# Two chunks of the shared feed-forward moved ahead of the expert tiles, in-place residual sums, and the tile-table round trip moved to the sync queue

A Trainium2 kernel in raw Bass, reviewed for correctness before it was run.

## The reference

~~~python
import numpy as np
import jax
import jax.numpy as jnp
def _softmax(x, axis=-1):
    return jax.nn.softmax(x, axis=axis)
def _gelu(x):
    return jax.nn.gelu(x, approximate=True)
def _silu(x):
    return jax.nn.silu(x)
def _sigmoid(x):
    return jax.nn.sigmoid(x)
def _layernorm(x, axis=-1, eps=1e-05):
    m = jnp.mean(x, axis=axis, keepdims=True)
    v = jnp.var(x, axis=axis, keepdims=True)
    return (x - m) / jnp.sqrt(v + eps)
def _scatter_add(tgt, idx, src, axis=0):
    return tgt.at[idx].add(src)
def _segment_sum(src, seg, n):
    return jax.ops.segment_sum(src, seg, n)
kernel_name = 'mk_flamingo_gated_d1_seqx_r8_08fc00'
def setup_inputs(seed: int=0):
    np.random.seed(seed)
    _w = jnp.asarray
    def _rec_inputs():
        import jax
        import jax.numpy as jnp
        _rk = jax.random.key(seed)
        x = 7.22e-05 + 1 * jax.random.normal(jax.random.fold_in(_rk, 1), (64, 128, 128), jnp.float32)
        _lenS = 128 - jax.random.randint(jax.random.fold_in(_rk, 7), (64,), 0, max(1, 128 // 4) + 1, jnp.int32)
        _lenS2 = 77 - jax.random.randint(jax.random.fold_in(_rk, 8), (64,), 0, max(1, 77 // 4) + 1, jnp.int32)
        _ctx_768P = jax.random.normal(jax.random.fold_in(_rk, 11), (64, 16, 96), jnp.float32)
        _ctx_768c = jax.random.dirichlet(jax.random.fold_in(_rk, 511), 0.3 * jnp.ones((16,), jnp.float32), (64, 77))
        _ctx_768t = jnp.einsum('bsk,bkd->bsd', _ctx_768c, _ctx_768P)
        _ctx_768t = _ctx_768t * jax.lax.rsqrt(jnp.mean(jnp.square(_ctx_768t)) + 1e-12) * 0.953939
        ctx_768 = -0.000191848 + 0.999787 * (_ctx_768t + 0.3 * jax.random.normal(jax.random.fold_in(_rk, 611), (64, 77, 96), jnp.float32))
        _g = jax.random.normal(jax.random.fold_in(_rk, 9001), (2, 1), jnp.float32)
        _g = jnp.sign(_g) * jnp.maximum(jnp.abs(_g), 1.0) + (_g == 0) * 1.0
        g_xattn = _g[0]
        g_ffn = _g[1]
        return (x, ctx_768, g_xattn, g_ffn)
    x, ctx_768, g_xattn, g_ffn = _rec_inputs()
    def _L0_xattn_setup():
        import jax, jax.numpy as jnp
        import numpy as np
        NUM_HEADS = 16
        CLAMP = 10000.0
        key = jax.random.key(seed)
        ks = jax.random.split(key, 8)
        B, Nq, Nkv, Cq, Ckv = (4, 256, 256, 128, 96)
        s_q = 1.0 / np.sqrt(Cq)
        s_kv = 1.0 / np.sqrt(Ckv)
        return {'query': jax.random.normal(ks[0], (B, Nq, Cq), jnp.float32), 'key_value': jax.random.normal(ks[1], (B, Nkv, Ckv), jnp.float32), 'Wq': jax.random.normal(ks[2], (Cq, Cq), jnp.float32) * s_q, 'bq': jnp.zeros((Cq,), jnp.float32), 'Wk': jax.random.normal(ks[3], (Ckv, Cq), jnp.float32) * s_kv, 'bk': jnp.zeros((Cq,), jnp.float32), 'Wv': jax.random.normal(ks[4], (Ckv, Cq), jnp.float32) * s_kv, 'bv': jnp.zeros((Cq,), jnp.float32), 'Wo': jax.random.normal(ks[5], (Cq, Cq), jnp.float32) * s_q, 'bo': jnp.zeros((Cq,), jnp.float32)}
    _L0_xattn_all = _L0_xattn_setup()
    _L0_xattn_in = {k: v for k, v in _L0_xattn_all.items() if k in ('Wq', 'bq', 'Wk', 'bk', 'Wv', 'bv', 'Wo', 'bo')}
    del _L0_xattn_all
    def _L0_ffn_setup():
        import jax, jax.numpy as jnp
        import numpy as np
        TOPK = 4
        key = jax.random.key(seed)
        ks = jax.random.split(key, 9)
        B, T, D = (4, 256, 128)
        E, H = (32, 128)
        HS = H * TOPK
        s = lambda k, shape, fan: jax.random.normal(k, shape, dtype=jnp.float32) / np.sqrt(fan)
        return {'x': jax.random.normal(ks[0], (B, T, D), dtype=jnp.float32), 'router_w': s(ks[1], (E, D), D), 'router_bias': jnp.zeros((E,), dtype=jnp.float32), 'gate_w': s(ks[2], (E, H, D), D), 'up_w': s(ks[3], (E, H, D), D), 'down_w': s(ks[4], (E, D, H), H), 'sgate_w': s(ks[5], (HS, D), D), 'sup_w': s(ks[6], (HS, D), D), 'sdown_w': s(ks[7], (D, HS), HS)}
    _L0_ffn_all = _L0_ffn_setup()
    _L0_ffn_in = {k: v for k, v in _L0_ffn_all.items() if k in ('router_w', 'router_bias', 'gate_w', 'up_w', 'down_w', 'sgate_w', 'sup_w', 'sdown_w')}
    del _L0_ffn_all
    return {'x': x, 'ctx_768': ctx_768, 'g_xattn': g_xattn, 'g_ffn': g_ffn, 'L0_xattn_Wq': _L0_xattn_in['Wq'], 'L0_xattn_bq': _L0_xattn_in['bq'], 'L0_xattn_Wk': _L0_xattn_in['Wk'], 'L0_xattn_bk': _L0_xattn_in['bk'], 'L0_xattn_Wv': _L0_xattn_in['Wv'], 'L0_xattn_bv': _L0_xattn_in['bv'], 'L0_xattn_Wo': _L0_xattn_in['Wo'], 'L0_xattn_bo': _L0_xattn_in['bo'], 'L0_ffn_router_w': _L0_ffn_in['router_w'], 'L0_ffn_router_bias': _L0_ffn_in['router_bias'], 'L0_ffn_gate_w': _L0_ffn_in['gate_w'], 'L0_ffn_up_w': _L0_ffn_in['up_w'], 'L0_ffn_down_w': _L0_ffn_in['down_w'], 'L0_ffn_sgate_w': _L0_ffn_in['sgate_w'], 'L0_ffn_sup_w': _L0_ffn_in['sup_w'], 'L0_ffn_sdown_w': _L0_ffn_in['sdown_w']}
def reference(x, ctx_768, g_xattn, g_ffn, L0_xattn_Wq, L0_xattn_bq, L0_xattn_Wk, L0_xattn_bk, L0_xattn_Wv, L0_xattn_bv, L0_xattn_Wo, L0_xattn_bo, L0_ffn_router_w, L0_ffn_router_bias, L0_ffn_gate_w, L0_ffn_up_w, L0_ffn_down_w, L0_ffn_sgate_w, L0_ffn_sup_w, L0_ffn_sdown_w):
    import jax
    import jax.numpy as jnp
    def _L0_xattn_ref(query, key_value, Wq, bq, Wk, bk, Wv, bv, Wo, bo):
        import jax, jax.numpy as jnp
        import numpy as np
        NUM_HEADS = 16
        CLAMP = 10000.0
        B, Nq, Cq = query.shape
        Nkv = key_value.shape[1]
        H = NUM_HEADS
        D = Cq // H
        scale = D ** (-0.5)
        q = (query @ Wq + bq).reshape(B, Nq, H, D).transpose(0, 2, 1, 3)
        k = (key_value @ Wk + bk).reshape(B, Nkv, H, D).transpose(0, 2, 1, 3)
        v = (key_value @ Wv + bv).reshape(B, Nkv, H, D).transpose(0, 2, 1, 3)
        attn = jnp.einsum('bhqd,bhkd->bhqk', q, k) * scale
        attn = jnp.clip(attn, -CLAMP, CLAMP)
        attn = jax.nn.softmax(attn, axis=-1)
        attn = jnp.where(jnp.any(jnp.isnan(attn)), jnp.asarray(1.0 / Nkv, attn.dtype), attn)
        x = jnp.einsum('bhqk,bhkd->bqhd', attn, v).reshape(B, Nq, Cq)
        return x @ Wo + bo
    def _L0_ffn_ref(x, router_w, router_bias, gate_w, up_w, down_w, sgate_w, sup_w, sdown_w):
        import jax, jax.numpy as jnp
        import numpy as np
        TOPK = 4
        B, T, D = x.shape
        flat = x.reshape(B * T, D)
        logits = flat.astype(jnp.float32) @ router_w.T + router_bias
        scores = jax.nn.softmax(logits, axis=-1)
        topk_scores, topk_idx = jax.lax.top_k(scores, TOPK)
        topk_scores = topk_scores / jnp.clip(topk_scores.sum(axis=-1, keepdims=True), 1e-12, None)
        h = jax.nn.silu(jnp.einsum('nd,ehd->neh', flat, gate_w)) * jnp.einsum('nd,ehd->neh', flat, up_w)
        expert_out = jnp.einsum('neh,edh->ned', h, down_w)
        sel = jnp.take_along_axis(expert_out, topk_idx[:, :, None], axis=1)
        out = (sel * topk_scores.astype(flat.dtype)[:, :, None]).sum(axis=1)
        out = out + jax.nn.silu(flat @ sgate_w.T) * (flat @ sup_w.T) @ sdown_w.T
        return out.reshape(B, T, D)
    x = x + jnp.tanh(g_xattn[0]) * _L0_xattn_ref(_layernorm(x, axis=-1), ctx_768, L0_xattn_Wq, L0_xattn_bq, L0_xattn_Wk, L0_xattn_bk, L0_xattn_Wv, L0_xattn_bv, L0_xattn_Wo, L0_xattn_bo)
    x = x + jnp.tanh(g_ffn[0]) * _L0_ffn_ref(_layernorm(x, axis=-1), L0_ffn_router_w, L0_ffn_router_bias, L0_ffn_gate_w, L0_ffn_up_w, L0_ffn_down_w, L0_ffn_sgate_w, L0_ffn_sup_w, L0_ffn_sdown_w)
    return x
_drawn_inputs = setup_inputs
def setup_inputs(seed=0):
    import zlib
    import numpy as np
    out = dict(_drawn_inputs(seed))
    spreads = {'L0_xattn_bq': (0.0, 0.1),
     'L0_xattn_bk': (0.0, 0.1),
     'L0_xattn_bv': (0.0, 0.1),
     'L0_xattn_bo': (0.0, 0.1),
     'L0_ffn_router_bias': (0.0, 0.1)}
    factors = {}
    for name, (base, spread) in spreads.items():
        noise = np.random.default_rng([zlib.crc32(name.encode()), seed]).standard_normal(out[name].shape)
        drawn = base * np.exp(spread * noise) if base else spread * noise
        out[name] = jnp.asarray(drawn.astype(out[name].dtype))
    for name, factor in factors.items():
        out[name] = (out[name] * factor).astype(out[name].dtype)
    return out
~~~

## The kernel before

This version passed the check below.

Parts that the change does not touch are left out, as marked.

~~~python
from contextlib import ExitStack
import concourse.bass as bass
from concourse import mybir
F32 = mybir.dt.float32
BF16 = mybir.dt.bfloat16
U32 = mybir.dt.uint32
I32 = mybir.dt.int32
ALU = mybir.AluOpType
ACT = mybir.ActivationFunctionType
AX_X = mybir.AxisListType.X
B, T, D = 64, 128, 128
NKV, CKV = 77, 96
NH = 16
HD = D // NH
CLAMP = 10000.0
EPS = 1e-5
E, H = 32, 128
TOPK = 4
HS = 512
NS = HS // 128
TOKENS = B * T
CHUNKS = B // 4
ROW = D + 1
STRIDE = TOKENS + 128
DUMMY = E * STRIDE
XROWS = DUMMY + 128
TILES = 288
U3 = 8
TG = TILES // U3
TW = 2 * U3 + 2
PADS_SP = 20
NOWHERE = 1 << 20
C_ID, C_TRI, C_ONE, C_IOTA, C_EOFF, C_T, C_DEST, C_STEP, C_PADD, C_P, C_MASK, C_IND, C_END = (
    0, 128, 256, 384, 416, 448, 458, 462, 466, 467, 468, 472, 484)
W_Q, W_O, W_R, W_SG, W_SU, W_SD, W_END = 0, 128, 256, 288, 800, 1312, 1824
V_RB, V_BO, V_BQ, V_GX, V_GF, V_END = 0, 32, 160, 161, 162, 163
GH = 4
NG = NH // GH
GK = GH * NKV
CH = -(-GK // 128)
LASTCH = GK - 128 * (CH - 1)
FILLS = NG * CH // 4
GC = GH * HD + GH
GS = 4 * GC
PROBS = NG * GK + 128 * CH - GK
def build(nc, x, ctxT, wk, wv, wts, vecs, consts, gu, dn, out):
    x_rows = nc.dram_tensor("x_rows", (XROWS, ROW), F32).ap()
    y_rows = nc.dram_tensor("y_rows", (TOKENS * TOPK, D), F32).ap()
    tab_dram = nc.dram_tensor("tab_dram", (TG, TW), I32).ap()
    with ExitStack() as stack:
        def sb(name, shape, dt=F32):
            return stack.enter_context(nc.sbuf_tensor(name, shape, dt))
        def sem(name):
            return stack.enter_context(nc.semaphore(name))
# ... lines 55 to 62 left out
        w_dn = sb("w_dn", [128, E * D])
        x_all = sb("x_all", [128, B * D])
        x2T_all = sb("x2T_all", [128, TOKENS])
        gates = sb("gates", [128, B * TOPK])
        tg = sb("tg", [128, 2])
        eps = sb("eps", [128, 1])
        bq_s = sb("bq_s", [128, 1])
# ... lines 70 to 143 left out
        ps = stack.enter_context(nc.psum_tensor("ps", [128, 8, 512], F32))
# ... lines 145 to 155 left out
        S = {n: sem(n) for n in names.split()}
# ... lines 157 to 165 left out
        yld_in, out_sent = sems("yld_in"), sems("out_sent")
        sg_p, ssg_d, hs_d, sy_p, take_d, acc_d = (sem(n) for n in ("sg_p", "ssg_d", "hs_d", "sy_p", "take_d", "acc_d"))
        def need(eng, s, count):
            if not isinstance(count, int) or count > 0:
# ... lines 170 to 175 left out
        def pipeline(eng, step):
            for i in range(-2, 4):
                step(i, i % 2, lambda k, i=i: 0 <= i + k < B)
            with eng.Fori(1, B // 4 - 1) as j:
                for u in range(4):
                    step(4 * j + u, u % 2, lambda k: True)
            for i in range(B - 4, B + 3):
                step(i, i % 2, lambda k, i=i: 0 <= i + k < B)
        def upto(m, u, each, slots=2):
            return each * ((m - u) // slots) if isinstance(m, int) else each // slots * (m - u)
        def counts(eng, j, last=0, dma=False):
            per_body, each = (1, 16) if dma else (U3 // 4, 1)
            return [each * (per_body * j + k) if isinstance(j, int) else eng.snap(each * (per_body * j + k))
                    for k in range(last + 1)]
        def tile_done(eng, places, n, u):
            need(eng, places[u % len(places)], n[u // len(places) + 1])
        def numbers(eng, numbers_sb, at, n, top):
            return nc.values_load_multi_w_load_instructions(
                numbers_sb[0:1, bass.ds(at, n)], engines=[eng.engine], min_val=0, max_val=top,
                skip_runtime_bounds_check_because="the table is computed within its bounds")[1]
        block = stack.enter_context(nc.Block())
        @block.sync
        def _(sp):
            sp.dma_start(cst[:, :], consts).then_inc(s_cst, 16)
            sp.dma_start(vec[:, :], vecs).then_inc(s_vec, 16)
            xv = x.rearrange("b t d -> t b d")
            at = 0
            for q, n in enumerate((2, 14, 16, 32)):
                sp.dma_start(x_all[:, at * D:(at + n) * D].rearrange("p (b d) -> p b d", d=D),
                             xv[:, at:at + n, :]).then_inc(s_x[q], 16)
                at += n
                if q == 0:
                    sp.dma_start(wk_sb[:, :], wk).then_inc(s_wkv, 16)
                    sp.dma_start(wv_sb[:, :], wv).then_inc(s_wkv, 16)
                    for m in range(2):
                        sp.dma_start(ctx_sb[:, m, :], ctxT[:, m * NKV:(m + 1) * NKV]).then_inc(ctx_in[m], 16)
                    sp.dma_start(w[:, :], wts).then_inc(s_w, 16)
            def step(i, u, has):
                if has(2) and not (isinstance(i, int) and i < 0):
                    need(sp, kv_p, i + 1)
                    sp.dma_start(ctx_sb[:, u, :], ctxT[:, bass.ds((i + 2) * NKV, NKV)]).then_inc(ctx_in[u], 16)
            sp.dma_start(w_gu[:, :], gu).then_inc(s_moe, 16)
            sp.dma_start(w_dn[:, :], dn).then_inc(s_moe, 16)
            sp.wait_ge(s_pad, 3)
            sp.dma_start(x_rows[DUMMY:DUMMY + 128, :], pad[:, :]).then_inc(t_padded, 16)
            pipeline(sp, step)
            sp.wait_ge(t_basei, 1)
            with sp.Fori(0, PADS_SP // 4) as e:
                for first in numbers(sp, basei, 4 * e, 4, XROWS - 128):
                    sp.dma_start(x_rows[bass.ds(first, 128), :], pad[:, :]).then_inc(t_padded, 16)
            sp.wait_ge(t_load, 16)
            sp.wait_ge(t_padded, 16 * (PADS_SP + 1))
            sp.wait_ge(t_padded2, 16 * (E - PADS_SP))
            for u in range(2):
                sp.wait_ge(sent[u], 64 * (B // 2))
            def load_tiles(j):
                firsts = numbers(sp, tab_sb, j * TW, U3, XROWS - 128)
                n = counts(sp, j - 1, U3 // 4) if not isinstance(j, int) or j else [0] * U3
                for u in range(U3):
                    tile_done(sp, didx_d, n, u)
                    sp.dma_start(xin[:, u, :], x_rows[bass.ds(firsts[u], 128), :]).then_inc(xin_in[u], 16)
            load_tiles(0)
            with sp.Fori(1, TG) as j:
                load_tiles(j)
            for u in range(U3):
                sp.wait_ge(y_sent[u], 16 * TG)
            yv = y_rows.rearrange("(t p k) d -> p t (k d)", p=T, k=TOPK)
            outv = out.rearrange("b t d -> t b d")
            def load_y(c, v):
                need(sp, acc_d, 4 * TOPK * (c - 1))
                sp.dma_start(yld[:, v, :, :, :].rearrange("p q k d -> p q (k d)"),
                             yv[:, bass.ds(4 * c, 4), :]).then_inc(yld_in[v], 16)
            def store(c, v):
                need(sp, acc_d, 4 * TOPK * (c + 1))
                sp.dma_start(outv[:, bass.ds(4 * c, 4), :], acc[:, v, 0, :, :]).then_inc(out_sent[v], 16)
            for v in range(2):
                load_y(v, v)
            with sp.Fori(0, CHUNKS // 2 - 1) as j:
                for v in range(2):
                    store(2 * j + v, v)
                    load_y(2 * j + v + 2, v)
            for v in range(2):
                store(CHUNKS - 2 + v, v)
            for v in range(2):
                sp.wait_ge(out_sent[v], 16 * (CHUNKS // 2))
        @block.gpsimd
        def _(pool):
# ... lines 263 to 269 left out
            def step(i, u, has):
# ... lines 271 to 274 left out
                if has(0):
                    need_first(pool, xn_d, i + 1)
                    xi = x_all[:, bass.ds(i * D, D)]
                    nc.gpsimd.tensor_tensor(xi, xi, bias2[:, :], ALU.add).then_inc(xb_d, 1)
                if has(2):
                    m = i + 2
# ... lines 281 to 286 left out
                    nc.gpsimd.tensor_tensor(xn[:, u, :], xc[:, :], rs1[:, u:u + 1].broadcast_to([128, D]),
                                            ALU.mult).then_inc(xn_d, 1)
                if has(-3):
                    m, v = i - 3, o
# ... lines 291 to 295 left out
                    nc.gpsimd.tensor_tensor(dest[:, v, :], dest[:, 1 - v, :], cst[:, C_STEP:C_STEP + TOPK],
                                            ALU.add).then_inc(dest_d, 1)
                    for k in range(TOPK):
                        nc.gpsimd.indirect_dma_start(
# ... lines 300 to 318 left out
        def _(act):
            act.wait_ge(s_vec, 16)
            nc.scalar.activation(tg[:, :], vec[:, V_GX:V_GF + 1], ACT.Tanh).then_inc(s_tg, 1)
            nc.scalar.mul(bq_s[:, :], vec[:, V_BQ:V_BQ + 1], HD ** -0.5).then_inc(s_bq, 1)
            nc.scalar.preload_act_table_set("natural_log_exp_and_others")
# ... lines 324 to 326 left out
            def step(i, u, has):
# ... lines 328 to 392 left out
                    nc.scalar.copy(vt[0:LASTCH, o, CH - 1, :, 0:GH * HD],
                                   ps_f[0:LASTCH, (CH - 1) * D:CH * D].rearrange("p (g d) -> p g d", g=NG)
                                   ).then_inc(vt_d, 1)
                if has(-2):
                    need(act, x2T_p, i - 1)
                    need(act, lg_p, i - 2)
                    nc.scalar.copy(x2T[:, :], ps_b[:, 0:T]).then_inc(x2T_d, 1)
                    nc.scalar.copy(x2T_all[:, bass.ds((i - 2) * T, T)], ps_b[:, 0:T]).then_inc(x2Ta_d, 1)
                if has(0):
                    exp(1)
            pipeline(act, step)
            nc.scalar.preload_act_table(ACT.Silu)
            act.wait_ge(t_tab, 2)
            act.dma_start(tab_dram, tab[0:TG, :]).then_inc(t_store, 16)
            act.wait_ge(t_store, 16)
            act.dma_start(tab_sb[:, :], tab_dram.rearrange("(o n) k -> o (n k)", o=1)).then_inc(t_load, 16)
            def evac(n, u):
                tile_done(act, xT_p, n, u)
                nc.scalar.copy(xT[:, u % 2, :], bank[u % 2][:, 0:128]).then_inc(xT_d[u % 4], 1)
            def silu(n, u):
                tile_done(act, gu_p, n, u)
                nc.scalar.activation(sg[:, u % 2, :], bank[2 + u % 2][:, 0:H], ACT.Silu).then_inc(sg_d[u % 4], 1)
            def h_turned(n, u):
                tile_done(act, hT_p, n, u)
                nc.scalar.copy(hT[:, u % 2, :], bank[4 + u % 2][:, 0:128]).then_inc(hT_d[u % 4], 1)
            def body(j, first=False, last=False):
                n = counts(act, j, U3 // 4 + 1)
                for u in range(U3):
                    silu(n, u)
                    if not (first and u == 0):
                        h_turned(n, u - 1)
                    if not (last and u >= U3 - 2):
                        evac(n, u + 2)
            for u in range(2):
                evac(counts(act, 0, 1), u)
            body(0, first=True)
            with act.Fori(1, TG - 1) as j:
                body(j)
            body(TG - 1, last=True)
            h_turned(counts(act, TG - 1, U3 // 4), U3 - 1)
            def ssilu(n, u):
                need(act, sg_p, 2 * n + 1)
                need(act, hs_d, n - 1)
                nc.scalar.activation(ssg[:, u % 2, :], bank[u % 2][:, :], ACT.Silu).then_inc(ssg_d, 1)
            for n in range(4):
                ssilu(n, n)
            with act.Fori(1, B // 4) as j:
                for u in range(4):
                    ssilu(4 * j + u, u)
        @block.vector
        def _(dve):
            nc.vector.memset(prob[:, :, NG * GK:PROBS], 0.0).then_inc(s_zero, 1)
            nc.vector.memzero(vt[:, :, :, :, :]).then_inc(s_zero, 1)
            nc.vector.memzero(qT[:, :, :, :]).then_inc(s_zero, 1)
            nc.vector.memset(eps[:, :], EPS).then_inc(s_eps, 1)
            dve.wait_ge(s_cst, 16)
            nc.vector.tensor_copy(tri[:, :], cst[:, C_TRI:C_TRI + 128]).then_inc(s_tri, 1)
            nc.vector.tensor_copy(ones[:, :], cst[:, C_ONE:C_ONE + 128]).then_inc(s_tri, 1)
            nc.vector.tensor_copy(base[:, 0, :], cst[:, C_EOFF:C_EOFF + E]).then_inc(s_base0, 1)
# ... lines 452 to 458 left out
            dve.wait_ge(s_tg, 1)
            nc.vector.tensor_scalar(bias2[:, :], vec[:, V_BO:V_BO + D], tg[:, 0:1], None, ALU.mult).then_inc(s_b2g, 1)
            dve.wait_ge(s_base0, 1)
            mask = cst[:, C_MASK:C_MASK + GH].unsqueeze(1).unsqueeze(3).broadcast_to([128, 2, GH, NKV])
            def step(i, u, has):
# ... lines 464 to 474 left out
                if has(2):
                    m = i + 2
                    nc.vector.bn_stats(st1[:, u, :], x_all[:, bass.ds(m * D, D)]).then_inc(st1_d, 1)
                if has(-2):
                    need(dve, rden_d, i - 1)
                    need(dve, oT_p, i - 2)
                    nc.vector.tensor_tensor(
                        o_sb[:, :].rearrange("p (g a d) -> p g a d", a=GH, d=HD),
                        ov[:, :, 0:GH * HD].rearrange("p g (a d) -> p g a d", a=GH),
                        rden[:, :].rearrange("p (g a) -> p g a", a=GH).unsqueeze(3).broadcast_to([128, NG, GH, HD]),
                        ALU.mult).then_inc(on_d, 1)
                if has(2):
                    need(dve, xn_d, i + 1)
# ... lines 488 to 496 left out
                if has(1):
# ... lines 498 to 500 left out
                    nc.vector.tensor_tensor(
                        kvbd[:, o, :, :, :],
                        ps_f[:, 0:2 * NKV].rearrange("p (n k) -> p n k", n=2).unsqueeze(2).broadcast_to(
                            [128, 2, GH, NKV]), mask, ALU.mult).then_inc(kv_d, 1)
                if has(-3):
                    m = i - 3
                    need(dve, lg_p, m + 1)
                    nc.vector.tensor_tensor(lg[:, :], ps_b[:, 0:E], vec[:, V_RB:V_RB + E], ALU.add).then_inc(lg_d, 1)
                    need(dve, lg_d, m + 1)
                    need_first(dve, e4_d, m)
                    nc.vector.max(top[:, :], lg[:, :]).then_inc(top_d, 1)
                    need(dve, top_d, m + 1)
                    nc.vector.tensor_scalar(ntop[:, :], top[:, 0:1], -1.0, None, ALU.mult).then_inc(ntop_d, 1)
                    nc.vector.max_index(idx[:, :], top[:, :], lg[:, :]).then_inc(idx_d, 1)
                if has(0):
# ... lines 516 to 526 left out
                if has(0):
                    need(dve, mx_d, 2 * i + 2)
                    nc.vector.tensor_scalar(mxc[:, :], mx[:, :], -CLAMP, CLAMP, ALU.max, ALU.min).then_inc(mxc_d, 1)
                xi = x_all[:, bass.ds((i - 2) * D, D)] if has(-2) else None
                def difference(n):
                    nc.vector.scalar_tensor_tensor(
# ... lines 533 to 537 left out
                if has(-2):
                    need(dve, y_p, i - 1)
                    need(dve, xb_d, i - 1)
                    nc.vector.scalar_tensor_tensor(out=xi, in0=ps_b[:, 0:D], scalar=tg[:, 0:1], in1=xi,
                                                   op0=ALU.mult, op1=ALU.add).then_inc(x1_d, 1)
                if has(0):
                    need(dve, mxc_d, i + 1)
# ... lines 545 to 549 left out
                if has(-3):
                    m, v = i - 3, o
                    need(dve, pre_p, m + 1)
                    need(dve, base_d, m)
                    nc.vector.tensor_tensor(pos[:, :], ps_b[:, 0:E], base[:, v, :], ALU.add).then_inc(pos_d, 1)
                    nc.vector.tensor_tensor(base[:, 1 - v, :], ps_b[:, E:2 * E], base[:, v, :],
                                            ALU.add).then_inc(base_d, 1)
                if has(-2):
                    need_first(dve, st2_d, i - 1)
# ... lines 559 to 561 left out
                if has(-3):
                    m, v = i - 3, o
                    need(dve, pos_d, m + 1)
                    nc.vector.tensor_tensor(prod[:, :, :], onehot[:, :, :],
                                            pos[:, :].unsqueeze(1).broadcast_to([128, TOPK, E]),
                                            ALU.mult).then_inc(prod_d, 1)
                if has(-2):
                    m = i - 2
                    need(dve, rs2_d, m + 1)
                    need(dve, sent[u], upto(m, u, 64))
                    nc.vector.tensor_scalar(payload[:, u, :, 0:D], xi.unsqueeze(1).broadcast_to([128, TOPK, D]),
                                            mv2[:, 0:1], rs2[:, :], ALU.subtract, ALU.mult).then_inc(x2_d, 1)
                if has(-3):
                    m, v = i - 3, o
                    need(dve, prod_d, m + 1)
                    nc.vector.reduce_sum(slotf[:, :], prod[:, :, :], AX_X).then_inc(slotf_d, 1)
                    need(dve, e4_d, m + 1)
                    nc.vector.reciprocal(rse4[:, :], se4[:, :]).then_inc(rse_d, 1)
                    need(dve, slotf_d, m + 1)
                    nc.vector.tensor_copy(slot[:, v, :], slotf[:, :]).then_inc(slot_d, 1)
                    need(dve, rse_d, m + 1)
                    nc.vector.tensor_scalar(gates[:, bass.ds(m * TOPK, TOPK)], e4[:, :], rse4[:, :], tg[:, 1:2],
                                            ALU.mult, ALU.mult).then_inc(gate_d, 1)
            pipeline(dve, step)
            steps = [0]
            def link(ins):
                steps[0] += 1
                ins.then_inc(t_step, 1)
                dve.wait_ge(t_step, steps[0])
            last = base[:, B % 2, :]
            dve.wait_ge(base_d, B)
            nc.vector.tensor_copy(basei[:, :], base[0:1, B % 2, :]).then_inc(t_basei, 1)
            nc.vector.tensor_scalar(padidx[:, :], last, cst[:, C_P:C_P + 1], None, ALU.add).then_inc(t_padidx, 1)
            link(nc.vector.tensor_tensor(cnt[:, :], last, cst[:, C_EOFF:C_EOFF + E], ALU.subtract))
            link(nc.vector.tensor_scalar(cnti[:, :], cnt[:, :], 127.0, None, ALU.add))
            link(nc.vector.tensor_single_scalar(ntilei[:, :], cnti[:, :], 7, ALU.logical_shift_right))
            link(nc.vector.tensor_copy(ntile[:, :], ntilei[:, :]))
            link(nc.vector.tensor_tensor_scan(ends[:, :], cst[:, C_ONE:C_ONE + E], ntile[:, :], 0.0,
                                              ALU.mult, ALU.add))
            link(nc.vector.tensor_tensor(starts[:, :], ends[:, :], ntile[:, :], ALU.subtract))
            link(nc.vector.scalar_tensor_tensor(out=adj[:, :], in0=starts[:, :], scalar=-128.0,
                                                in1=cst[:, C_EOFF:C_EOFF + E], op0=ALU.mult, op1=ALU.add))
            tnum = cst[:, C_T:C_T + U3 + 2]
            wide = [128, U3 + 2, E]
            link(nc.vector.tensor_tensor(past[:, :, :], tnum.unsqueeze(2).broadcast_to(wide),
                                         ends[:, :].unsqueeze(1).broadcast_to(wide), ALU.is_ge))
            link(nc.vector.reduce_sum(et[:, :], past[:, :, :], AX_X))
            nc.vector.tensor_scalar(tab[:, U3:TW], et[:, :], float(E - 1), None, ALU.min).then_inc(t_tab, 1)
            half = [128, U3, E]
            link(nc.vector.tensor_scalar(valid[:, :], et[:, 2:], float(E), None, ALU.is_lt))
            link(nc.vector.tensor_tensor(oht[:, :, :], iota.unsqueeze(1).broadcast_to(half),
                                         et[:, 2:].unsqueeze(2).broadcast_to(half), ALU.is_equal))
            link(nc.vector.tensor_tensor(past[:, 0:U3, :], oht[:, :, :],
                                         adj[:, :].unsqueeze(1).broadcast_to(half), ALU.mult))
            link(nc.vector.reduce_sum(srow[:, :], past[:, 0:U3, :], AX_X))
            link(nc.vector.tensor_scalar(trow[:, :], tnum[:, 2:], 128.0, float(-DUMMY), ALU.mult, ALU.add))
            link(nc.vector.tensor_tensor(row2[:, :], trow[:, :], valid[:, :], ALU.mult))
            link(nc.vector.tensor_tensor(trow[:, :], row2[:, :], srow[:, :], ALU.add))
            nc.vector.tensor_scalar(tab[:, 0:U3], trow[:, :], float(DUMMY), None, ALU.add).then_inc(t_tab, 1)
            def hidden(n, u):
                tile_done(dve, sg_d, n, u)
                nc.vector.tensor_tensor(h[:, u % 2, :], sg[:, u % 2, :], bank[2 + u % 2][:, H:2 * H],
                                        ALU.mult).then_inc(h_d[u % 4], 1)
            def take_dest(n16, u):
                tile_done(dve, y_sent, n16, u - U3)
                nc.vector.tensor_copy(didx[:, u:u + 1], xin[:, u, D:ROW].bitcast(U32)).then_inc(didx_d[u % 4], 1)
            def result(n, u):
                tile_done(dve, dn_p, n, u)
                nc.vector.tensor_copy(y_sb[:, u % U3, :], bank[6 + u % 2][:, 0:D]).then_inc(y_d[u % 4], 1)
            def body(j, first=False):
                n, n16 = counts(dve, j, U3 // 4), counts(dve, j, dma=True)
                for u in range(U3):
                    hidden(n, u)
                    take_dest(n16, u)
                    if not (first and u < 2):
                        result(n, u - 2)
            body(0, first=True)
            with dve.Fori(1, TG) as j:
                body(j)
            for u in range(2):
                result(counts(dve, TG), u - 2)
            def shared_hidden(n, u):
                need(dve, ssg_d, n + 1)
                need(dve, sg_p, 2 * n + 2)
                need(dve, sy_p, 4 * (n - 1))
                nc.vector.tensor_tensor(hs[:, u % 2, :], ssg[:, u % 2, :], bank[2 + u % 2][:, :],
                                        ALU.mult).then_inc(hs_d, 1)
            def take(c, v):
                need(dve, out_sent[v], 8 * (c - v))
                for q in range(4):
                    need(dve, sy_p, 16 * c + 12 + q + 1)
                    nc.vector.scalar_tensor_tensor(out=acc[:, v, 0, q, :], in0=bank[4 + q][:, 0:D],
                                                   scalar=tg[:, 1:2], in1=x_all[:, bass.ds((4 * c + q) * D, D)],
                                                   op0=ALU.mult, op1=ALU.add).then_inc(take_d, 1)
            def combine(c, v, k):
                if k == 0:
                    need(dve, yld_in[v], 8 * (c - v) + 16)
                    need(dve, take_d, 4 * c + 4)
                else:
                    need(dve, acc_d, 4 * (TOPK * c + k))
                for q in range(4):
                    nc.vector.scalar_tensor_tensor(out=acc[:, v, (k + 1) % 2, q, :], in0=yld[:, v, q, k, :],
                                                   scalar=gates[:, bass.ds((4 * c + q) * TOPK + k, 1)],
                                                   in1=acc[:, v, k % 2, q, :], op0=ALU.mult,
                                                   op1=ALU.add).then_inc(acc_d, 1)
            for n in range(4):
                shared_hidden(n, n)
            for v in range(2):
                dve.wait_ge(yld_in[v], 16)
            def chunk(c, v):
                for u in range(4):
                    shared_hidden(4 * c + u, u)
                    if u == 0:
                        take(c - 1, 1 - v)
                    combine(c - 1, 1 - v, u)
            chunk(1, 1)
            chunk(2, 0)
            with dve.Fori(1, CHUNKS // 2 - 1) as j:
                chunk(2 * j + 1, 1)
                chunk(2 * j + 2, 0)
            chunk(CHUNKS - 1, 1)
            take(CHUNKS - 1, 1)
            for k in range(TOPK):
                combine(CHUNKS - 1, 1, k)
        @block.tensor
        def _(pe):
            pe.wait_ge(s_cst, 16)
            pe.wait_ge(s_w, 16)
            pe.wait_ge(s_wkv, 32)
            pe.wait_ge(s_vec, 16)
            pe.wait_ge(s_tri, 2)
            pe.wait_ge(s_zero, 4)
            def step(i, u, has):
                o = 1 - u
                def turn(f):
                    m = i - 1
                    need(pe, exp_d, 2 * m + (1 if f == 0 else 2))
                    need(pe, pt_d, FILLS * m + f)
                    for n in range(4):
                        g, c = divmod(4 * f + n, CH)
                        at = g * GK + 128 * c
                        r = nc.tensor.transpose(ps_p[:, n * T:(n + 1) * T], prob[:, o, at:at + 128], ident)
                    r.then_inc(pt_p, 1)
                def context(f):
# ... lines 706 to 710 left out
                    for n in range(4):
                        g, c = divmod(4 * f + n, CH)
                        near = min(max(g - 1, 0), NG - 3)
                        at = g * GS - (g - near) * GC
                        r = nc.tensor.matmul(ps_o[:, at:at + 3 * GC], pT[:, f, n, :],
                                             vt[:, o, c, near:near + 3, :].rearrange("p g c -> p (g c)"),
                                             start=c == 0, stop=c == CH - 1)
                    r.then_inc(pv_p, 1)
                def keys_values():
                    if has(1):
                        m = i + 1
                        need(pe, ctx_in[o], upto(m, o, 16) + 16)
                        need(pe, vt_d, 2 * m)
                        for n, wkv in enumerate((wk_sb, wv_sb)):
                            r = nc.tensor.matmul(ps_f[:, n * NKV:(n + 1) * NKV], wkv[:, :], ctx_sb[:, o, :],
                                                 start=True, stop=True)
                        r.then_inc(kv_p, 1)
                if has(0):
# ... lines 729 to 731 left out
                for g in range(NG):
                    if g == 2:
                        keys_values()
                    if g == 2 and has(-3):
                        need(pe, x2Ta_d, i - 2)
                        nc.tensor.matmul(ps_b[:, 0:E], x2T[:, :], w[:, W_R:W_R + E], start=True,
                                         stop=True).then_inc(lg_p, 1)
                    if g == 2 and has(-1):
                        turn(0)
                    if g == 2 and has(0):
                        need(pe, diff_d, 2 * i)
                    if has(0):
                        r = nc.tensor.matmul(bank[g][:, 0:GK], qT[:, u, g, :],
                                             kvbd[:, u, 0, :, :].rearrange("p a k -> p (a k)"), start=True, stop=True)
                        if g % 2:
                            r.then_inc(s_p, 1)
                if has(1):
                    need(pe, kv_d, i + 2)
                    need(pe, xn_d, i + 2)
                    nc.tensor.transpose(ps_f[:, 0:T], xn[:, o, :], ident).then_inc(xnT_p, 1)
                if has(-2):
                    need(pe, on_d, i - 1)
                    need(pe, lg_d, i - 2)
                    nc.tensor.transpose(ps_b[:, 0:T], o_sb[:, :], ident).then_inc(oT_p, 1)
                if has(-1):
                    turn(1)
                if has(1):
                    need(pe, xnT_d, i + 2)
                    nc.tensor.matmul(ps_f[:, 0:T], w[:, W_Q:W_Q + D], xnT[:, o, :], start=True,
                                     stop=True).then_inc(q_p, 1)
                if has(-2):
                    need(pe, oT_d, i - 1)
                    nc.tensor.matmul(ps_b[:, 0:D], oT[:, :], w[:, W_O:W_O + D], start=True, stop=True).then_inc(y_p, 1)
                if has(-1):
                    context(0)
                if has(-3):
                    m = i - 3
                    need(pe, oh_d, m + 1)
                    need(pe, x1_d, m + 2 if has(-2) else 0)
                    for n, lhs in enumerate((tri, ones)):
                        for k in range(TOPK):
                            r = nc.tensor.matmul(ps_b[:, n * E:(n + 1) * E], lhs[:, :], onehot[:, k, :],
                                                 start=k == 0, stop=k == TOPK - 1)
                    r.then_inc(pre_p, 1)
                if has(-1):
                    turn(2)
                if has(1):
                    need(pe, q_d, i + 2)
                    for c in range(CH):
                        n = min(128, GK - 128 * c)
                        r = nc.tensor.transpose(
                            ps_f[0:n, c * D:(c + 1) * D],
                            kvbd[:, o, 1, :, :].rearrange("p a k -> p (a k)")[:, 128 * c:128 * c + n], ident)
                    r.then_inc(vt_p, 1)
                if has(-1):
                    context(1)
                if has(-1):
                    context(2)
                if has(-2):
                    need(pe, x2_d, i - 1)
                    need(pe, base_d, i - 2)
                    nc.tensor.transpose(ps_b[:, 0:T], payload[:, u, 0, 0:D], ident).then_inc(x2T_p, 1)
            pipeline(pe, step)
            pe.wait_ge(s_moe, 32)
            pe.wait_ge(t_load, 16)
            def turn_x(n16, u):
                tile_done(pe, xin_in, n16, u)
                nc.tensor.transpose(bank[u % 2][:, 0:128], xin[:, u % U3, 0:D], ident).then_inc(xT_p[u % 4], 1)
            def gate_up(n, u, e):
                tile_done(pe, xT_d, n, u)
                nc.tensor.matmul(bank[2 + u % 2][:, 0:2 * H], xT[:, u % 2, :], w_gu[:, bass.ds(e * (2 * H), 2 * H)],
                                 start=True, stop=True).then_inc(gu_p[u % 4], 1)
            def turn_h(n, u):
                tile_done(pe, h_d, n, u)
                nc.tensor.transpose(bank[4 + u % 2][:, 0:128], h[:, u % 2, :], ident).then_inc(hT_p[u % 4], 1)
            def down(n, u, e):
                tile_done(pe, hT_d, n, u)
                nc.tensor.matmul(bank[6 + u % 2][:, 0:D], hT[:, u % 2, :], w_dn[:, bass.ds(e * D, D)], start=True,
                                 stop=True).then_inc(dn_p[u % 4], 1)
            def tiles(j, first=False, last=False):
                es = numbers(pe, tab_sb, j * TW + U3, U3 + 2, E - 1)
                n, n16 = counts(pe, j, U3 // 4), counts(pe, j, 2, dma=True)
                for u in range(U3):
                    gate_up(n, u, es[u + 2])
# ... lines 816 to 822 left out
            for u in range(2):
                turn_x(counts(pe, 0, 1, dma=True), u)
            tiles(0, first=True)
            with pe.Fori(1, TG - 1) as j:
                tiles(j)
            es = tiles(TG - 1, last=True)
            n = counts(pe, TG - 1, U3 // 4)
            turn_h(n, U3 - 1)
            down(n, U3 - 2, es[U3])
            tile_done(pe, y_d, n, U3 - 3)
            down(n, U3 - 1, es[U3 + 1])
            for u in range(4):
                pe.wait_ge(y_d[u], TILES // 4)
            pe.wait_ge(x2Ta_d, B)
            def shared_up(c, n, u):
                need(pe, ssg_d, n - 1)
                need(pe, hs_d, n - 1)
                for which, (at, bk) in enumerate(((W_SG, u % 2), (W_SU, 2 + u % 2))):
                    nc.tensor.matmul(bank[bk][:, :], w[:, at + 128 * u:at + 128 * (u + 1)],
                                     x2T_all[:, bass.ds(c * 512, 512)], start=True, stop=True).then_inc(sg_p, 1)
            def shared_down(n, u):
                need(pe, hs_d, n + 1)
                for q in range(4):
                    if u == 0:
                        need(pe, take_d, n - 4 + q + 1)
                    nc.tensor.matmul(bank[4 + q][:, 0:D], hs[:, u % 2, q * 128:(q + 1) * 128],
                                     w[:, W_SD + 128 * u:W_SD + 128 * (u + 1)], start=u == 0,
                                     stop=u == NS - 1).then_inc(sy_p, 1)
            shared_up(0, 0, 0)
            for u in range(1, 4):
                shared_up(0, u, u)
                shared_down(u - 1, u - 1)
            with pe.Fori(1, B // 4) as c:
                for u in range(4):
                    shared_up(c, 4 * c + u, u)
                    shared_down(4 * c + u - 1, (u - 1) % 4)
            shared_down(B - 1, 3)
def kernel(**inp):
    import numpy as np
    import concourse.bacc as bacc
    from concourse.bass_utils import run_bass_kernel_spmd as run
    def arr(name):
        return np.asarray(inp[name])
    def rep(v):
        return np.broadcast_to(v, (128, v.size))
# ... lines 868 to 882 left out
    consts[:, C_IND:C_IND + CH * GH] = (row[:, :, None] // NKV == np.arange(GH)).reshape(128, -1)
    sd = arr("L0_ffn_sdown_w").T.reshape(NS, 128, D).transpose(1, 0, 2).reshape(128, HS)
    wts = np.concatenate([arr("L0_xattn_Wq"), arr("L0_xattn_Wo"), arr("L0_ffn_router_w").T,
                          arr("L0_ffn_sgate_w").T, arr("L0_ffn_sup_w").T, sd], axis=1)
# ... lines 887 to 900 left out
    aps = [nc.dram_tensor(f"in_{k}", v.shape, mybir.dt.from_np(v.dtype), kind="ExternalInput").ap()
           for k, v in ins.items()]
    out = nc.dram_tensor("out", (B, T, D), F32, kind="ExternalOutput").ap()
# ... lines 904 to 907 left out
~~~

## The change

The change fills the gap between the attention pipeline and the expert tiles, when the tile table is built, stored and reloaded and the padding rows are written. The tensor, scalar and vector engines now compute the first `EARLY = 2` chunks of the shared feed-forward in that gap. Their results are added in place into `x_all`, so they need no slot of `acc`, and `combine` starts from `x_all`. The table's DRAM round trip moves from the scalar queue to the sync queue, its store between two parts of the padding loop and its reload after them, and the late loops start at chunk 2.

~~~diff
--- before.py
+++ after.py
@@ -19,8 +19,9 @@
 HS = 512
 NS = HS // 128
 TOKENS = B * T
 CHUNKS = B // 4
+EARLY = 2
 ROW = D + 1
 STRIDE = TOKENS + 128
 DUMMY = E * STRIDE
 XROWS = DUMMY + 128
@@ -219,11 +220,19 @@
             sp.wait_ge(s_pad, 3)
             sp.dma_start(x_rows[DUMMY:DUMMY + 128, :], pad[:, :]).then_inc(t_padded, 16)
             pipeline(sp, step)
             sp.wait_ge(t_basei, 1)
-            with sp.Fori(0, PADS_SP // 4) as e:
+            def paddings(e):
                 for first in numbers(sp, basei, 4 * e, 4, XROWS - 128):
                     sp.dma_start(x_rows[bass.ds(first, 128), :], pad[:, :]).then_inc(t_padded, 16)
+            with sp.Fori(0, 2) as e:
+                paddings(e)
+            sp.wait_ge(t_tab, 2)
+            sp.dma_start(tab_dram, tab[0:TG, :]).then_inc(t_store, 16)
+            with sp.Fori(2, PADS_SP // 4) as e:
+                paddings(e)
+            sp.wait_ge(t_store, 16)
+            sp.dma_start(tab_sb[:, :], tab_dram.rearrange("(o n) k -> o (n k)", o=1)).then_inc(t_load, 16)
             sp.wait_ge(t_load, 16)
             sp.wait_ge(t_padded, 16 * (PADS_SP + 1))
             sp.wait_ge(t_padded2, 16 * (E - PADS_SP))
             for u in range(2):
@@ -401,12 +410,14 @@
                 if has(0):
                     exp(1)
             pipeline(act, step)
             nc.scalar.preload_act_table(ACT.Silu)
-            act.wait_ge(t_tab, 2)
-            act.dma_start(tab_dram, tab[0:TG, :]).then_inc(t_store, 16)
-            act.wait_ge(t_store, 16)
-            act.dma_start(tab_sb[:, :], tab_dram.rearrange("(o n) k -> o (n k)", o=1)).then_inc(t_load, 16)
+            def ssilu(n, u):
+                need(act, sg_p, 2 * n + 1)
+                need(act, hs_d, n - 1)
+                nc.scalar.activation(ssg[:, u % 2, :], bank[u % 2][:, :], ACT.Silu).then_inc(ssg_d, 1)
+            for n in range(4 * EARLY):
+                ssilu(n, n % 4)
             def evac(n, u):
                 tile_done(act, xT_p, n, u)
                 nc.scalar.copy(xT[:, u % 2, :], bank[u % 2][:, 0:128]).then_inc(xT_d[u % 4], 1)
             def silu(n, u):
@@ -429,15 +440,9 @@
             with act.Fori(1, TG - 1) as j:
                 body(j)
             body(TG - 1, last=True)
             h_turned(counts(act, TG - 1, U3 // 4), U3 - 1)
-            def ssilu(n, u):
-                need(act, sg_p, 2 * n + 1)
-                need(act, hs_d, n - 1)
-                nc.scalar.activation(ssg[:, u % 2, :], bank[u % 2][:, :], ACT.Silu).then_inc(ssg_d, 1)
-            for n in range(4):
-                ssilu(n, n)
-            with act.Fori(1, B // 4) as j:
+            with act.Fori(EARLY, CHUNKS) as j:
                 for u in range(4):
                     ssilu(4 * j + u, u)
         @block.vector
         def _(dve):
@@ -582,8 +587,20 @@
                     need(dve, rse_d, m + 1)
                     nc.vector.tensor_scalar(gates[:, bass.ds(m * TOPK, TOPK)], e4[:, :], rse4[:, :], tg[:, 1:2],
                                             ALU.mult, ALU.mult).then_inc(gate_d, 1)
             pipeline(dve, step)
+            def shared_hidden(n, u):
+                need(dve, ssg_d, n + 1)
+                need(dve, sg_p, 2 * n + 2)
+                need(dve, sy_p, 4 * (n - 1))
+                nc.vector.tensor_tensor(hs[:, u % 2, :], ssg[:, u % 2, :], bank[2 + u % 2][:, :],
+                                        ALU.mult).then_inc(hs_d, 1)
+            def take(c):
+                for q in range(4):
+                    xq = x_all[:, bass.ds((4 * c + q) * D, D)]
+                    need(dve, sy_p, 16 * c + 12 + q + 1)
+                    nc.vector.scalar_tensor_tensor(out=xq, in0=bank[4 + q][:, 0:D], scalar=tg[:, 1:2], in1=xq,
+                                                   op0=ALU.mult, op1=ALU.add).then_inc(take_d, 1)
             steps = [0]
             def link(ins):
                 steps[0] += 1
                 ins.then_inc(t_step, 1)
@@ -606,8 +623,9 @@
             link(nc.vector.tensor_tensor(past[:, :, :], tnum.unsqueeze(2).broadcast_to(wide),
                                          ends[:, :].unsqueeze(1).broadcast_to(wide), ALU.is_ge))
             link(nc.vector.reduce_sum(et[:, :], past[:, :, :], AX_X))
             nc.vector.tensor_scalar(tab[:, U3:TW], et[:, :], float(E - 1), None, ALU.min).then_inc(t_tab, 1)
+            shared_hidden(0, 0)
             half = [128, U3, E]
             link(nc.vector.tensor_scalar(valid[:, :], et[:, 2:], float(E), None, ALU.is_lt))
             link(nc.vector.tensor_tensor(oht[:, :, :], iota.unsqueeze(1).broadcast_to(half),
                                          et[:, 2:].unsqueeze(2).broadcast_to(half), ALU.is_equal))
@@ -617,8 +635,13 @@
             link(nc.vector.tensor_scalar(trow[:, :], tnum[:, 2:], 128.0, float(-DUMMY), ALU.mult, ALU.add))
             link(nc.vector.tensor_tensor(row2[:, :], trow[:, :], valid[:, :], ALU.mult))
             link(nc.vector.tensor_tensor(trow[:, :], row2[:, :], srow[:, :], ALU.add))
             nc.vector.tensor_scalar(tab[:, 0:U3], trow[:, :], float(DUMMY), None, ALU.add).then_inc(t_tab, 1)
+            for n in range(1, 4 * EARLY):
+                shared_hidden(n, n % 4)
+                if n % 4 == 0:
+                    take(n // 4 - 1)
+            take(EARLY - 1)
             def hidden(n, u):
                 tile_done(dve, sg_d, n, u)
                 nc.vector.tensor_tensor(h[:, u % 2, :], sg[:, u % 2, :], bank[2 + u % 2][:, H:2 * H],
                                         ALU.mult).then_inc(h_d[u % 4], 1)
@@ -639,49 +662,37 @@
             with dve.Fori(1, TG) as j:
                 body(j)
             for u in range(2):
                 result(counts(dve, TG), u - 2)
-            def shared_hidden(n, u):
-                need(dve, ssg_d, n + 1)
-                need(dve, sg_p, 2 * n + 2)
-                need(dve, sy_p, 4 * (n - 1))
-                nc.vector.tensor_tensor(hs[:, u % 2, :], ssg[:, u % 2, :], bank[2 + u % 2][:, :],
-                                        ALU.mult).then_inc(hs_d, 1)
-            def take(c, v):
-                need(dve, out_sent[v], 8 * (c - v))
-                for q in range(4):
-                    need(dve, sy_p, 16 * c + 12 + q + 1)
-                    nc.vector.scalar_tensor_tensor(out=acc[:, v, 0, q, :], in0=bank[4 + q][:, 0:D],
-                                                   scalar=tg[:, 1:2], in1=x_all[:, bass.ds((4 * c + q) * D, D)],
-                                                   op0=ALU.mult, op1=ALU.add).then_inc(take_d, 1)
             def combine(c, v, k):
                 if k == 0:
                     need(dve, yld_in[v], 8 * (c - v) + 16)
                     need(dve, take_d, 4 * c + 4)
                 else:
                     need(dve, acc_d, 4 * (TOPK * c + k))
+                if k == 1:
+                    need(dve, out_sent[v], 8 * (c - v))
                 for q in range(4):
-                    nc.vector.scalar_tensor_tensor(out=acc[:, v, (k + 1) % 2, q, :], in0=yld[:, v, q, k, :],
-                                                   scalar=gates[:, bass.ds((4 * c + q) * TOPK + k, 1)],
-                                                   in1=acc[:, v, k % 2, q, :], op0=ALU.mult,
-                                                   op1=ALU.add).then_inc(acc_d, 1)
-            for n in range(4):
-                shared_hidden(n, n)
-            for v in range(2):
-                dve.wait_ge(yld_in[v], 16)
+                    nc.vector.scalar_tensor_tensor(
+                        out=acc[:, v, (k + 1) % 2, q, :], in0=yld[:, v, q, k, :],
+                        scalar=gates[:, bass.ds((4 * c + q) * TOPK + k, 1)],
+                        in1=acc[:, v, k % 2, q, :] if k else x_all[:, bass.ds((4 * c + q) * D, D)],
+                        op0=ALU.mult, op1=ALU.add).then_inc(acc_d, 1)
             def chunk(c, v):
                 for u in range(4):
                     shared_hidden(4 * c + u, u)
                     if u == 0:
-                        take(c - 1, 1 - v)
+                        take(c - 1)
                     combine(c - 1, 1 - v, u)
-            chunk(1, 1)
-            chunk(2, 0)
+            for u in range(4):
+                shared_hidden(4 * EARLY + u, u)
+                for n in range(EARLY * u, EARLY * (u + 1)):
+                    combine(n // TOPK, n // TOPK % 2, n % TOPK)
             with dve.Fori(1, CHUNKS // 2 - 1) as j:
                 chunk(2 * j + 1, 1)
                 chunk(2 * j + 2, 0)
             chunk(CHUNKS - 1, 1)
-            take(CHUNKS - 1, 1)
+            take(CHUNKS - 1)
             for k in range(TOPK):
                 combine(CHUNKS - 1, 1, k)
         @block.tensor
         def _(pe):
@@ -791,8 +802,30 @@
                     need(pe, x2_d, i - 1)
                     need(pe, base_d, i - 2)
                     nc.tensor.transpose(ps_b[:, 0:T], payload[:, u, 0, 0:D], ident).then_inc(x2T_p, 1)
             pipeline(pe, step)
+            def shared_up(c, n, u):
+                need(pe, ssg_d, n - 1)
+                need(pe, hs_d, n - 1)
+                for which, (at, bk) in enumerate(((W_SG, u % 2), (W_SU, 2 + u % 2))):
+                    nc.tensor.matmul(bank[bk][:, :], w[:, at + 128 * u:at + 128 * (u + 1)],
+                                     x2T_all[:, bass.ds(c * 512, 512)], start=True, stop=True).then_inc(sg_p, 1)
+            def shared_down(n, u):
+                need(pe, hs_d, n + 1)
+                for q in range(4):
+                    if u == 0:
+                        need(pe, take_d, n - 4 + q + 1)
+                    nc.tensor.matmul(bank[4 + q][:, 0:D], hs[:, u % 2, q * 128:(q + 1) * 128],
+                                     w[:, W_SD + 128 * u:W_SD + 128 * (u + 1)], start=u == 0,
+                                     stop=u == NS - 1).then_inc(sy_p, 1)
+            pe.wait_ge(base_d, B)
+            pe.wait_ge(x2Ta_d, B)
+            shared_up(0, 0, 0)
+            for n in range(1, 4 * EARLY):
+                shared_up(n // 4, n, n % 4)
+                shared_down(n - 1, (n - 1) % 4)
+            shared_down(4 * EARLY - 1, 3)
+            pe.wait_ge(take_d, 4 * EARLY)
             pe.wait_ge(s_moe, 32)
             pe.wait_ge(t_load, 16)
             def turn_x(n16, u):
                 tile_done(pe, xin_in, n16, u)
@@ -832,28 +865,13 @@
             tile_done(pe, y_d, n, U3 - 3)
             down(n, U3 - 1, es[U3 + 1])
             for u in range(4):
                 pe.wait_ge(y_d[u], TILES // 4)
-            pe.wait_ge(x2Ta_d, B)
-            def shared_up(c, n, u):
-                need(pe, ssg_d, n - 1)
-                need(pe, hs_d, n - 1)
-                for which, (at, bk) in enumerate(((W_SG, u % 2), (W_SU, 2 + u % 2))):
-                    nc.tensor.matmul(bank[bk][:, :], w[:, at + 128 * u:at + 128 * (u + 1)],
-                                     x2T_all[:, bass.ds(c * 512, 512)], start=True, stop=True).then_inc(sg_p, 1)
-            def shared_down(n, u):
-                need(pe, hs_d, n + 1)
-                for q in range(4):
-                    if u == 0:
-                        need(pe, take_d, n - 4 + q + 1)
-                    nc.tensor.matmul(bank[4 + q][:, 0:D], hs[:, u % 2, q * 128:(q + 1) * 128],
-                                     w[:, W_SD + 128 * u:W_SD + 128 * (u + 1)], start=u == 0,
-                                     stop=u == NS - 1).then_inc(sy_p, 1)
-            shared_up(0, 0, 0)
+            shared_up(EARLY, 4 * EARLY, 0)
             for u in range(1, 4):
-                shared_up(0, u, u)
-                shared_down(u - 1, u - 1)
-            with pe.Fori(1, B // 4) as c:
+                shared_up(EARLY, 4 * EARLY + u, u)
+                shared_down(4 * EARLY + u - 1, u - 1)
+            with pe.Fori(EARLY + 1, CHUNKS) as c:
                 for u in range(4):
                     shared_up(c, 4 * c + u, u)
                     shared_down(4 * c + u - 1, (u - 1) % 4)
             shared_down(B - 1, 3)
~~~

## The check

The check is the build for the chip, then a run in the instruction-level simulator with its race detector on. The run must end, and the outputs must be finite and agree with the reference within bounds. The ways it can end:

A. it passes
B. a data race: two accesses to the same memory (SBUF, PSUM or DRAM) that nothing orders, a PSUM bank conflict among them
C. a semaphore race: a wait that different increments can meet, or an increment or clear that is not ordered with a wait and can change what the wait sees
D. deadlock or hang: instructions wait on each other for ever, whether the build finds the cycle, the simulator stops, or the run times out
E. NaN or inf turns up in an output or on the way
F. wrong values: finite, but they differ from the reference by more than the check allows
G. a read of memory that was never written or still holds another tile's data, or an access out of bounds
H. the build refuses the kernel: no space, an operand or instruction that the hardware rules do not allow, or a check of the builder such as low-precision accumulation
I. the chip stops the program with an error

## The review, before the run

**PSUM handover from the pipeline.** This place deserves the least trust. Previously PE first reused the banks after `t_load`, which came after the whole pipeline on ACT and DVE. Now it starts after `pe.wait_ge(base_d, B)` and `pe.wait_ge(x2Ta_d, B)`.
- `base_d` reaches 64 at DVE step B+2, on the last visible DVE read of `ps_b`. Earlier DVE reads of scores, `ov` and `ps_f` precede it in program order.
- `x2Ta_d` reaches 64 at ACT step B+1, on a copy near that step's end. Step B+2 has only `has(-3)` work. On ACT that appears to be the exponentials behind `e4_d`, whose inputs `top` and `ntop` are in SBUF.
- GpSimd cannot touch PSUM, as the Trainium skill's PSUM page says. All eight banks are therefore free.

**Early phase, counted.**
- PE issues up(0), then up(n), down(n-1) for n = 1..7, then down(7).
- DVE issues hidden 0..4, take(0), hidden 5..7, take(1). ACT issues ssilu 0..7.
- Tightest point: down(4) needs `hs_d` 5 and `take_d` 1..4. take(0) follows hidden(4) and needs `sy_p` 13..16 from down(3), which PE issues before down(4). There is no cycle.
- hidden(0), inside the table chain, needs `ssg_d` 1 and `sg_p` 2. These depend only on the finished pipeline, so `t_tab` still reaches 2.
- Reuse of `ssg`, `hs` and banks 0–3 is covered by `hs_d` n-1, `sy_p` 4(n-1), `ssg_d` n-1 and `hs_d` n-1.

**Into and out of the expert tiles.**
- `pe.wait_ge(take_d, 4 * EARLY)` means DVE has read banks 4–7. PE has also seen `hs_d` 8, and hidden(7) waited for `ssg_d` 8, so banks 0–3 are read too.
- On leaving, the four `y_d` waits cover banks 0–7 as before. up(8)'s own waits of 7 are already met, just as up(0)'s were skipped in the old code.

**Late loops.**
- PE: static n = 8..11, then `Fori(EARLY + 1, CHUNKS)` for 12..63, then down(63).
- ACT: `Fori(EARLY, CHUNKS)` gives n = 8..63.
- DVE: the static block does hidden 8..11 with all eight combine steps of chunks 0 and 1. The loop does chunks 3..14 with take and combine 2..13. The tail does chunk 15, combine 14, then take and combine 15. Each index appears once.
- down(12) needs `take_d` 9..12, supplied by take(2) after hidden(12); take(2) needs `sy_p` 45..48, supplied by down(11).

**`acc` and the store.**
- k = 0 writes slot 1, k = 1 slot 0, k = 2 slot 1, k = 3 slot 0. The store reads slot 0 only.
- The first write of slot 0 is at k = 1, where `need(dve, out_sent[v], 8 * (c - v))` now stands. For c = 2 it asks for 16, which is store(0).
- k = 0 overwrites slot 1, read by k = 3 of chunk c-2. The `acc_d` wait in chunk c-1 already covers that read.
- The dropped `yld_in` waits are inside `combine`: 16 for c = 0 and 1, 32 for c = 2.

**`x_all` in place.** GpSimd's additions are ordered by `xb_d`, and the x1 and payload uses are earlier on DVE than the last `base_d` increment, which `dve.wait_ge(base_d, B)` waits for before any `take`. `combine` at k = 0 waits `take_d` 4c+4. The arithmetic and its order are unchanged, and `tg[:, 1:2]` still scales the shared result.

**Sync queue.** The padding loops run e = 0..1 and 2..4, so 20 transfers plus the dummy block meet `16 * (PADS_SP + 1)`. The store follows `t_tab` 2, the reload follows `t_store` 16, and both readers of `tab_sb` wait for `t_load` 16. Nothing visible that leads to `t_tab` waits for SP's work after its pipeline.

**Uninitialised reads and build.** `w` is awaited at PE start, and `x2T_all` is complete at `x2Ta_d` 64. No new SBUF tensor or operand form appears. `preload_act_table(ACT.Silu)` precedes the early ssilu calls.

**Residual doubt.** The declarations of `hs` and `ssg` are not shown. If either shared bytes with `xin`, SP's first tile loads could overlap the early phase. Separate `sb()` allocations held on one stack make that unlikely.

Chances: A 0.90, B 0.04, C 0.01, D 0.02, E 0.005, F 0.01, G 0.005, H 0.01, I 0.00.

Forecast: A

## The result

The version passed the check.

## An earlier try

An earlier version of this change deadlocked:

~~~text
DeadlockException: Deadlock detected!
simulate(): machine quiescent with 25 timeline(s) still parked — deadlock:
  core 0 I-1799: parked on SemWait { wait: SyncWait { sync_type: semaphore, id: 246, ant_name: Some("sg_p"), wait_mode: sem_ge_reg, wait_value: None, wait_reg: Some("Activation_tmp_1795") }, receive_overhead_ns: 4 }
  core 0 I-2917: parked on SemWait { wait: SyncWait { sync_type: semaphore, id: 251, ant_name: Some("acc_d"), wait_mode: sem_ge_imm, wait_value: Some(20), wait_reg: None }, receive_overhead_ns: 7 }
  core 0 I-2918: parked on DeviceAcquire { device: Engine { engine: DVE, component: WAIT_STAGE }, role: OTHER, parts: DeviceParts { mask: 65535, mode: 0 } }
  core 0 I-2919: parked on DeviceAcquire { device: Engine { engine: DVE, component: WAIT_STAGE }, role: OTHER, parts: DeviceParts { mask: 65535, mode: 0 } }
  core 0 I-2920: parked on DeviceAcquire { device: Engine { engine: DVE, component: WAIT_STAGE }, role: OTHER, parts: DeviceParts { mask: 65535, mode: 0 } }
  core 0 I-2923: parked on DeviceAcquire { device: Engine { engine: DVE, component: WAIT_STAGE }, role: OTHER, parts: DeviceParts { mask: 65535, mode: 0 } }
[cut]
~~~

From that version to this one:

~~~diff
--- before.py
+++ after.py
@@ -679,20 +679,20 @@
                         op0=ALU.mult, op1=ALU.add).then_inc(acc_d, 1)
             def chunk(c, v):
                 for u in range(4):
                     shared_hidden(4 * c + u, u)
                     if u == 0:
                         take(c - 1)
                     combine(c - 1, 1 - v, u)
             for u in range(4):
                 shared_hidden(4 * EARLY + u, u)
-                for c in range(EARLY):
-                    combine(c, c % 2, u)
+                for n in range(EARLY * u, EARLY * (u + 1)):
+                    combine(n // TOPK, n // TOPK % 2, n % TOPK)
             with dve.Fori(1, CHUNKS // 2 - 1) as j:
                 chunk(2 * j + 1, 1)
                 chunk(2 * j + 2, 0)
             chunk(CHUNKS - 1, 1)
             take(CHUNKS - 1)
             for k in range(TOPK):
                 combine(CHUNKS - 1, 1, k)
         @block.tensor
         def _(pe):
~~~

## Which parts matter

Each of these was run through the same check:

- the change without its part at lines 405 to 439 (from `act.wait_ge(t_tab, 2)`) of the kernel before: deadlocked ("DeadlockException: Deadlock detected! / simulate(): machine quiescent with 21 timeline(s) still parked — deadlock: /   core 0 I-1606: parked on SemWait { wait: SyncWait { sync_type: semaphore, id: 179, ant_name: Some("t_tab"), wait_mode: sem_ge_imm, wait_value: Some(2), wait_reg: None }, receive_overhead_ns: 4 }")

## Why

**Deciding pair: the order of the combine steps.** For k above 0, `combine` waits with `need(dve, acc_d, 4 * (TOPK * c + k))`, and each call adds 4 to `acc_d`. That count is only right if all four steps of a chunk come before the next chunk's second step. The version that passes uses `for n in range(EARLY * u, EARLY * (u + 1))`, so the pairs (c, k) run 0,0 to 0,3 and then 1,0 to 1,3. At (1,1) five calls have gone before, `acc_d` is 20, and 20 is asked for.

The earlier try looped `for c in range(EARLY): combine(c, c % 2, u)`, so the order was (0,0), (1,0), (0,1), (1,1). At (1,1) only three calls had gone before and `acc_d` stood at 12. The wait for 20 comes first in the vector engine's program, and every remaining increment of `acc_d` comes after it in that same program. The engine waited for itself.

The log shows `acc_d` with `wait_value: Some(20)`. Only c = 1, k = 1 gives that value, since the sync queue's waits on `acc_d` are multiples of 16. By count `hs_d` was then 10. The tensor engine therefore stops in `shared_down` for n = 10, with `sg_p` at 24, while the scalar engine's `ssilu` for n = 12 needs 25. This fits the parked `sg_p` wait, but that register's value is not printed.

The order matters outside the vector engine too. `store` waits for `4 * TOPK * (c + 1)` and `load_y` for `4 * TOPK * (c - 1)`. Both read `acc_d` as a count of whole chunks in order.

**The scalar engine's part.** On the vector engine, `shared_hidden(0, 0)` stands between the two increments of `t_tab`, and it waits for `ssg_d` 1. With the scalar part left as it was, that engine reaches `act.wait_ge(t_tab, 2)` before its first `ssilu`, the only source of `ssg_d`. The vector engine, holding the second `t_tab` increment behind `shared_hidden(0, 0)`, waits for the scalar engine, which waits for that increment.

The run without this part parked on `t_tab` 2. The sync queue also waits for `t_tab` 2 there, and the printed line does not name its engine. In the full change the scalar engine has no `t_tab` wait and runs `for n in range(4 * EARLY)` right after its pipeline.

**PSUM going into and out of the early chunks.** `pe.wait_ge(base_d, B)` and `pe.wait_ge(x2Ta_d, B)` put the first shared matmul after the pipeline's last visible PSUM reads. `pe.wait_ge(take_d, 4 * EARLY)` puts the expert tiles after the last reads of banks 4 to 7. The visible code does not show that this last wait is needed: `turn_x` and `gate_up` write banks 0 to 3, `turn_h` waits for `h_d`, which the vector engine raises after `take(EARLY - 1)` in its program, and `down` follows through `hT_d`. Leaving it out was not run.

**`acc` slot 0.** `combine` now first writes it at k = 1, and the wait `need(dve, out_sent[v], 8 * (c - v))` moved there. For c = 2 it asks for 16, the completion of `store(0)`. Dropping it was not run.

**`x_all` as accumulator.** `take` writes in place, and `combine` at k = 0 waits for `take_d` at `4 * c + 4`, so each read follows its four writes.

**Table round trip.** Store, reload and use are joined by `t_tab` 2, `t_store` 16 and `t_load` 16. The padding loops still issue 8 + 12 transfers.

**Not settled.** The single part left out covers both the table transfers and the early `ssilu` calls, so it does not separate them. No run removes any of the PSUM, `out_sent` or `take_d` waits. Which of them are necessary is not shown by a run.

## On a chip

No run on a chip is shown. The Trainium skill's PSUM page says that engines meeting in one bank and quadrant raise an error and can return wrong data, so the new bank handovers rest on the quoted semaphore waits and on the simulator's race detector. Whether the earlier start saves time is not shown either.

## The review in hindsight

The forecast was right. The deciding steps were the tensor/vector trace, in particular "down(4) needs `hs_d` 5 and `take_d` 1..4", and the closing of the `t_tab` path: "hidden(0), inside the table chain, needs `ssg_d` 1 and `sg_p` 2." The run with a part left out confirms that this path is critical. The review did not say that this needs the scalar engine no longer to wait for `t_tab` before its `ssilu` calls.

There is one real gap. For the static vector block it wrote "hidden 8..11 with all eight combine steps of chunks 0 and 1" and "Each index appears once". The earlier try also had each index once and deadlocked. What separates the two is the order, and the wait `4 * (TOPK * c + k)` was never counted step by step there. Counting `acc_d` through the eight steps, with 20 against 20 at (1,1), would have closed it.

The place named as deserving least trust, the PSUM handover, had its waits. The shown deadlocks came from the combine order and from the scalar engine's `t_tab` wait.

## What to carry to other kernels

When a loop is unrolled or merged over two chunks, do not stop at checking that every index appears once. Walk the new order and compare each wait on a running count with the increments issued before it, above all when the waiting engine is the semaphore's only producer. When work is inserted between two increments of a semaphore, check that every engine this work depends on can reach its share without first waiting for the later increment.
